# A change to a kernel

A Trainium2 kernel in raw Bass. Each change is traced through the code before it is run; then its result is given, and at the end why.

## The inputs

From the reference program:

~~~python
kernel_name = 'mk_seq_postln_d1_jaxref_r4_e7b352'
~~~

The reference program's inputs, by name, type and shape:

~~~text
L0_attn_x: float32 [1, 4096, 256]
L0_attn_time_decay: float32 [256]
L0_attn_time_first: float32 [256]
L0_attn_time_mix_k: float32 [1, 1, 256]
L0_attn_time_mix_v: float32 [1, 1, 256]
L0_attn_time_mix_r: float32 [1, 1, 256]
L0_attn_Wk: float32 [256, 256]
L0_attn_Wv: float32 [256, 256]
L0_attn_Wr: float32 [256, 256]
L0_attn_Wo: float32 [256, 256]
L0_ffn_w_gate: int32 [768, 256]
L0_ffn_w_up: int32 [768, 256]
L0_ffn_w_down: int32 [256, 768]
~~~

## The kernel

This version passes the check below. Parts that the changes do not touch are left out, as marked.

~~~python
import concourse.bass as bass
from concourse import mybir
from contextlib import ExitStack
def rwkv_swiglu_kernel(nc: bass.Bass, xT: bass.AP, x: bass.AP, params: bass.AP, wk: bass.AP, wv: bass.AP,
                       wr: bass.AP, wo: bass.AP, wg: bass.AP, wu: bass.AP, wd: bass.AP, out: bass.AP):
    f32 = mybir.dt.float32
    f32r = mybir.dt.float32r
    i32 = mybir.dt.int32
    ALU = mybir.AluOpType
    ACT = mybir.ActivationFunctionType
    P = 128
    T, C = x.shape
    H = wd.shape[0]
    N = 512
    NC = T // N + 1
    CH = C // P
    NT = N // P
    NM = H // P
    NP = NM - 2
    NH = 3
    SCALE = 1.0 / 127.0
    EPS = 1e-5
    EXACT = 4096.0
    START = -1e38
    DECAY, FIRST, MIX = 0, 1, 2
    K, V, R = range(3)
    IN_NEW, IN_OLD, OUT = range(3)
    NW = 3
    CAP = 30.0
# ... lines 30 to 33 left out
    with ctx:
        def sb(name, shape, dt=f32):
            return ctx.enter_context(nc.sbuf_tensor(name, shape, dt))
        def ps(name, shape):
            return ctx.enter_context(nc.psum_tensor(name, shape, f32))
        def sem(name):
            return ctx.enter_context(nc.semaphore(name))
        xt = sb("xt", [P, CH, N + 1])
# ... lines 42 to 68 left out
        mix = sb("mix", [P, 2, 3, CH, N])
        pmax = sb("pmax", [P, CH, N + 1])
        state = sb("state", [P, 2, CH, N + 1])
# ... lines 72 to 96 left out
        res2 = sb("res2", [P, NT, C])
        stats2 = sb("stats2", [P, NT, 6])
        mv2 = sb("mv2", [P, NT, 2])
        lnv2 = sb("lnv2", [P, NT])
        rstd2 = sb("rstd2", [P, NT])
# ... lines 102 to 125 left out
        xt_in = sem("xt_in")
        xt2_in = sem("xt2_in")
# ... lines 128 to 130 left out
        stored = sem("stored")
# ... lines 132 to 147 left out
        num_ready_dve = sem("num_ready_dve")
# ... lines 149 to 154 left out
        dx_scaled = sem("dx_scaled")
# ... lines 156 to 158 left out
        v_ready = sem("v_ready")
# ... lines 160 to 165 left out
        state_carried = sem("state_carried")
# ... lines 167 to 169 left out
        den_ready = sem("den_ready")
        num_parts = sem("num_parts")
        ln_ready = sem("ln_ready")
        rec_ready = sem("rec_ready")
        recv_ready = sem("recv_ready")
        gated = sem("gated")
        rwkv_ready = sem("rwkv_ready")
# ... lines 177 to 182 left out
        shift1_ready = sem("shift1_ready")
# ... lines 184 to 197 left out
        mv2_ready = sem("mv2_ready")
        lnv2_ready = sem("lnv2_ready")
        rstd2_ready = sem("rstd2_ready")
        shift2_ready = sem("shift2_ready")
        y_ready = sem("y_ready")
        stored_tail = sem("stored_tail")
        y_upper_ready = sem("y_upper_ready")
# ... lines 205 to 207 left out
        def first(c):
            return isinstance(c, int) and c == 0
        def last(c):
            return isinstance(c, int) and c == NC - 1
        def steps(c):
            return N // 2 if isinstance(c, int) and c in (0, NC - 1) else N
        def start(c):
            return 0 if first(c) else c * N - N // 2
        def xt_of(c):
            return xt2 if isinstance(c, int) and c == 2 else xt
        def x1_of(c):
            return x1_last if last(c) else x1
        def gate_bank(c):
            return bank_c if last(c) else bank_a
        def up_bank(c):
            return bank_d if last(c) else bank_b
        def halved(c):
            return N // steps(c)
        def lows_ahead(c):
            return c * NP if first(c) else c * NP + (NM - NP)
        def place(c, i):
            return (1, 0, 2)[i] if isinstance(c, int) and c == 2 else i
        @block.sync
        def _(sp):
            def rows(c):
                return bass.ds(0 if first(c) else c * NT - NT // 2, steps(c) // P)
            def load_xt(c):
                if isinstance(c, int) and c == 3:
                    sp.wait_ge(last_steps_done, 1)
                    sp.wait_ge(r1_mixed, CH)
                elif not (isinstance(c, int) and c < 3):
                    sp.wait_ge(mixed, (c - 2) * (3 * CH))
                sp.dma_start(xt_of(c)[:, :, 0:steps(c) + 1],
                             xT_v[:, :, bass.ds(start(c), steps(c) + 1)]).then_inc(xt2_in if isinstance(c, int) and c == 2
                                                                                     else xt_in, 16)
            def load_xrow(c):
                if not first(c):
                    sp.wait_ge(res1_ready, c * 2)
                sp.dma_start(xrow[:, 0:steps(c) // P, :],
                             x_v[:, rows(c), :]).then_inc(xrow_in, 16)
            def store(c):
                sp.wait_ge(y_ready, c * NT + NT)
                sp.dma_start(out_v[:, rows(c), :], y[:, 0:steps(c) // P, :]).then_inc(stored, 16)
            def store_lower():
                c = NC - 2
                sp.wait_ge(y_ready, c * NT + 2)
                sp.dma_start(out_v[:, bass.ds(c * NT - NT // 2, 2), :], y[:, 0:2, :]).then_inc(stored_tail, 16)
            def store_upper():
                c = NC - 2
                sp.wait_ge(y_ready, c * NT + 3)
                sp.wait_ge(y_upper_ready, 1)
                sp.dma_start(out_v[:, bass.ds(c * NT - NT // 2 + 2, 2), :], y[:, 2:4, :]).then_inc(stored_tail, 16)
            def store_last(q):
                c = NC - 1
                sp.wait_ge(y_last_ready, q + 1)
                sp.dma_start(out_v[:, bass.ds(c * NT - NT // 2 + q, 1), :], y_last[:, q:q + 1, :]).then_inc(stored_tail, 16)
            sp.dma_start(xt0[:, 0, :], xT_v[:, 0, 0:steps(0) + 1]).then_inc(xt00_in, 16)
            sp.dma_start(xt0[:, 1, :], xT_v[:, 1, 0:steps(0) + 1]).then_inc(xt01_in, 16)
            sp.dma_start(wkT[:, 1, :], wk[P:2 * P, :]).then_inc(wk1_in, 16)
            load_xt(1)
            sp.dma_start(wg_i[:, :, :], wg.rearrange("(h p) n -> p h n", p=P)).then_inc(wg_in, 16)
            sp.dma_start(wu_i[:, :, :], wu.rearrange("(h p) n -> p h n", p=P)).then_inc(wu_in, 16)
            sp.dma_start(wd_i[:, :, :], wd.rearrange("(m p) c -> p m c", p=P)).then_inc(wd_in, 16)
            sp.dma_start(woT[:, :, :], wo.rearrange("(h p) d -> p h d", p=P)).then_inc(wo_in, 16)
            load_xrow(0)
            load_xt(2)
# ... lines 274 to 277 left out
            def store_and_loads(j):
                store(j - 2)
                load_xrow(j + 1)
                load_xt(j + 3)
            store_and_loads(2)
            with sp.Fori(3, NC - 4) as j:
                store_and_loads(j)
            store_and_loads(NC - 4)
            store(NC - 5)
            load_xrow(NC - 2)
            store(NC - 4)
            load_xrow(NC - 1)
            store(NC - 3)
            store_lower()
            store_upper()
            store_last(0)
            store_last(1)
            sp.wait_ge(stored, 16 * (NC - 2))
            sp.wait_ge(stored_tail, 4 * 16)
        @block.gpsimd
        def _(pool):
            def diff(c, h):
                if h == 0:
                    if c == 2:
                        pool.wait_ge(xt2_in, 16)
                    else:
                        pool.wait_ge(xt_in, (c if c < 2 else c - 1) * 16)
                n = steps(c)
                nc.gpsimd.tensor_tensor(dx[:, h, 0:n], xt_of(c)[:, h, 1:n + 1], xt_of(c)[:, h, 0:n],
                                        ALU.subtract).then_inc(dx_ready, 1)
            def mixing(c, s, i, h, count=1):
                pool.wait_ge(dx_scaled, (c - 1) * (3 * CH) + (place(c, i) * CH + h + 1))
                n = steps(c)
                nc.gpsimd.tensor_tensor(mix[:, s, i, h, 0:n], mix[:, s, i, h, 0:n], xt_of(c)[:, h, 0:n],
                                        ALU.add).then_inc(mixed, count)
            def den_sum(c, h):
                pool.wait_ge(bb_ready, c * CH + (h + 1))
                pool.wait_ge(wts_ready, c * (NW * CH) + (NW * h + NW))
                pool.wait_ge(rwkv_ready, c)
                n = steps(c)
                nc.gpsimd.tensor_tensor(den[:, h, 0:n], wts[:, OUT, h, 0:n], state[:, 1, h, 0:n],
                                        ALU.add).then_inc(den_ready, 1)
            def out_arg(c, h):
                pool.wait_ge(gap_ready, c * CH + (h + 1))
                n = steps(c)
                nc.gpsimd.tensor_scalar(wts[:, OUT, h, 0:n], gap[:, h, 0:n], par[:, FIRST, h:h + 1], CAP, ALU.add,
                                        ALU.min).then_inc(out_arg_ready, 1)
            def carry_max(c):
                pool.wait_ge(gap_ready, (c - 1) * CH + CH)
                n = steps(c - 1)
                nc.gpsimd.tensor_copy(pmax[:, :, 0:1], pmax[:, :, n:n + 1]).then_inc(pmax_carried, 1)
            def carry_state(c):
                pool.wait_ge(num_ready_dve, c)
                n = steps(c - 1)
                nc.gpsimd.tensor_copy(state[:, :, :, 0:1], state[:, :, :, n:n + 1]).then_inc(state_carried, 1)
            def norm2_upper(q):
                pool.wait_ge(rstd2_ready, NC - 1)
                pool.wait_ge(stored, (NC - 2) * 16)
                nc.gpsimd.tensor_scalar(y[:, q, :], res2[:, q, :], mv2[:, q, 0:1], rstd2[:, q:q + 1],
                                        ALU.subtract, ALU.mult).then_inc(y_upper_ready, 1)
            def low_part(c, m):
                pool.wait_ge(hhi_ready, c * NM + (m + 1))
                if not first(c):
                    pool.wait_ge(ffn_ready, c * 2)
                n = steps(c)
                nc.gpsimd.tensor_tensor(hlo[:, m, 0:n], hid[:, m % NH, 0:n], hhi[:, m, 0:n].bitcast(f32),
                                        ALU.subtract).then_inc(hlo_ready, 1)
            def mix_chunk(c, s, which=range(3)):
                for i in which:
                    for h in range(CH):
                        mixing(c, s, i, h)
            def diffs(c):
                for h in range(CH):
                    diff(c, h)
            def round_(j, s, ffn, ahead):
                if not last(j) and j > 1:
                    den_sum(j, 0)
                    den_sum(j, 1)
                if ffn:
                    for m in range(NM if j == 1 else NP):
                        low_part(j - 1, m)
                        if j == 1 and m == 1:
                            mixing(2, 0, V, 1)
                            den_sum(1, 0)
                        if j == 1 and m == 2:
                            den_sum(1, 1)
                if not last(j):
                    carry_state(j + 1)
                if ahead:
                    if j == 1:
                        pool.wait_ge(dx_scaled, 2 * (3 * CH))
                        pool.wait_ge(k2_mixed, CH)
                        diffs(3)
                    pool.wait_ge(rwkv_ready, j + 1)
                    if j == 1:
                        mixing(2, 0, R, 0)
                        mixing(2, 0, R, 1, CH + 1)
                    else:
                        diffs(j + 2)
                    mix_chunk(j + 2, s, [K, V] if j == 1 else range(3))
                if not last(j):
                    out_arg(j + 1, 0)
                    out_arg(j + 1, 1)
                    if not last(j + 1):
                        carry_max(j + 2)
                if j == 1:
                    mix_chunk(3, s, [R])
            nc.gpsimd.memset(ident[:, :], 0.0).then_inc(ident_zero, 1)
            pool.wait_ge(ident_zero, 1)
            nc.gpsimd.affine_select(out=ident[:, :], in_=ident[:, :], compare_op=ALU.not_equal, fill=1.0, base=0,
                                    pattern=[[-1, P]], channel_multiplier=1).then_inc(ident_ready, 1)
            for h in range(CH):
                pool.wait_ge(r0_scaled, h + 1)
                nc.gpsimd.tensor_tensor(mix0[:, R, h, :], mix0[:, R, h, :], xt0[:, h, 0:steps(0)],
                                        ALU.add).then_inc(r0_mixed, 1)
            pool.wait_ge(par_in, 16)
            out_arg(0, 0)
            diffs(1)
            out_arg(0, 1)
            carry_max(1)
            pool.wait_ge(rwkv_ready, 1)
            for w_out, w_int, w_in, w_ready in ((wg_r, wg_i, wg_in, wg_ready), (wu_r, wu_i, wu_in, wu_ready),
                                                (wd_r, wd_i, wd_in, wd_ready)):
                pool.wait_ge(w_in, 16)
                nc.gpsimd.tensor_copy(w_out[:, :, :], w_int[:, :, :]).then_inc(w_ready, 1)
            carry_state(1)
            out_arg(1, 0)
            out_arg(1, 1)
            carry_max(2)
            pool.wait_ge(dx_scaled, 3 * CH)
            for h in range(CH):
                pool.wait_ge(r1_mixed, h + 1)
                diff(2, h)
            mixing(2, 0, V, 0)
            pool.wait_ge(wide_ready, 1)
            any_wide = pool.value_load(wide[0:1, 0:1], min_val=0, max_val=1)
            with pool.If(any_wide == 1):
                pool.wait_ge(squares_ready, 6)
                pool.wait_ge(wg_ready, 1)
                pool.wait_ge(wu_ready, 1)
                for w_int, w_f32 in ((wg_i, wg_f), (wu_i, wu_f), (wd_i, wd_f)):
                    nc.gpsimd.tensor_copy(w_f32, w_int[:, :, :]).then_inc(ffn_w_f32_ready, 1)
            round_(1, 1, True, True)
# ... lines 421 to 429 left out
        def _(sc):
# ... lines 431 to 438 left out
            def scale_dx(c, s, i, h, count=1):
                sc.wait_ge(dx_ready, (c - 1) * CH + (h + 1))
                if not (isinstance(c, int) and c < 3):
                    sc.wait_ge([k_ready, v_ready, r_ready][i], (c - 1) * CH)
                n = steps(c)
                nc.scalar.activation(mix[:, s, i, h, 0:n], dx[:, h, 0:n], ACT.Copy,
                                     scale=par[:, MIX + i, h:h + 1]).then_inc(dx_scaled, count)
            def scale_chunk(c, s, which=range(3)):
                for i in which:
                    for h in range(CH):
                        scale_dx(c, s, i, h)
            def norm1(c):
                if last(c):
                    return
                sc.wait_ge(shift1_ready, c + 1)
                sc.wait_ge(x1T_ready, c * CH)
                sc.wait_ge(res2_ready, c * 2)
                for q in range(steps(c) // P):
                    nc.scalar.activation(x1_of(c)[:, q, :], res1[:, q, :], ACT.Identity, bias=shift1[:, q:q + 1],
                                         scale=rstd1[:, q:q + 1]).then_inc(x1_ready, halved(c))
            def norm2(c, rows):
                if 0 in rows:
                    sc.wait_ge(shift2_ready, c + 1)
                    if first(c):
                        sc.wait_ge(mixed, 3 * CH)
                        sc.wait_ge(k2_mixed, CH)
                    if not first(c):
                        sc.wait_ge(stored, c * 16)
                for q in rows:
                    nc.scalar.activation(y[:, q, :], res2[:, q, :], ACT.Identity, bias=shift2[:, q:q + 1],
                                         scale=rstd2[:, q:q + 1]).then_inc(y_ready, halved(c))
            def log_den(c):
                sc.wait_ge(den_ready, c * CH + CH)
                n = steps(c)
                nc.scalar.activation(den[:, :, 0:n], den[:, :, 0:n], ACT.Ln, scale=2.0).then_inc(ln_ready, 1)
            def reciprocal(c):
                sc.wait_ge(ln_ready, c + 1)
                n = steps(c)
                nc.scalar.activation(den[:, :, 0:n], den[:, :, 0:n], ACT.Exp, scale=-1.0).then_inc(rec_ready, 1)
            def receptance(c):
                sc.wait_ge(r_ready, c * CH + CH)
                if not first(c):
                    sc.wait_ge(gated, c)
                n = steps(c)
                nc.scalar.activation(recv[:, :, 0:n], bank_c[:, :, 0:n], ACT.Tanh, scale=0.5).then_inc(recv_ready, 1)
            def rstd(c, mv, lnv, rs, mv_ready, lnv_ready, rstd_ready):
                sc.wait_ge(mv_ready, c * NT + NT)
                nt = steps(c) // P
                nc.scalar.activation(lnv[:, 0:nt], mv[:, 0:nt, 1], ACT.Ln, bias=eps[:, 0:1]).then_inc(lnv_ready, 1)
                sc.wait_ge(lnv_ready, c + 1)
                nc.scalar.activation(rs[:, 0:nt], lnv[:, 0:nt], ACT.Exp, scale=-0.5).then_inc(rstd_ready, 1)
            def rstd_row(c, q, mv, lnv, rs, mv_ready, lnv_ready, rstd_ready):
                sc.wait_ge(mv_ready, c * NT + 2 * (q + 1))
                nc.scalar.activation(lnv[:, q:q + 1], mv[:, q:q + 1, 1], ACT.Ln,
                                     bias=eps[:, 0:1]).then_inc(lnv_ready, 1)
                sc.wait_ge(lnv_ready, c + q + 1)
                nc.scalar.activation(rs[:, q:q + 1], lnv[:, q:q + 1], ACT.Exp, scale=-0.5).then_inc(rstd_ready, 1)
            def x1_high(c, h):
                sc.wait_ge(x1T_ready, c * CH + (h + 1))
                if not first(c):
                    sc.wait_ge(up_ready, c * NM)
                n = steps(c)
                nc.scalar.activation(x1hi[:, h, 0:n], bank_b[:, h, 0:n], ACT.Copy).then_inc(x1hi_ready, 1)
            def silu(c, m):
                sc.wait_ge(gate_ready, c * NM + (m + 1))
                if not (first(c) and m < 2):
                    sc.wait_ge(hid_ready, c * NM + (m - 1))
                n = steps(c)
                nc.scalar.activation(act[:, m % 2, 0:n], gate_bank(c)[:, m % 2, 0:n], ACT.Silu,
                                     scale=SCALE).then_inc(act_ready, 1)
            def hid_high(c, m):
                sc.wait_ge(hid_ready, c * NM + (m + 1))
                if not first(c):
                    sc.wait_ge(ffn_ready, c * 2)
                n = steps(c)
                nc.scalar.activation(hhi[:, m, 0:n], hid[:, m % NH, 0:n], ACT.Copy).then_inc(hhi_ready, 1)
            def round_(j, s, ahead, nxt):
                sc.preload_act_table_set("silu_and_others")
                row_at = {1: 0, 2: 1, 3: 2, 4: 3} if not (isinstance(j, int) and j < 2) else {}
                for m in range(NM):
                    silu(j - 1, m)
                    if m == 0 and not (isinstance(j, int) and j == 1):
                        receptance(j)
                    if m == 1 and isinstance(j, int) and j == 1:
                        scale_dx(2, 0, V, 1)
                    if m == 3:
                        hid_high(j - 1, m - 1)
                    if m in row_at and row_at[m] < steps(j - 2) // P:
                        norm2(j - 2, [row_at[m]])
                    if m not in (0, 3) and not (last(j) and m == NM - 1):
                        hid_high(j - 1, m - 1)
                    if m == 2 and isinstance(j, int) and j == 1:
                        receptance(j)
                sc.preload_act_table_set("natural_log_exp_and_others")
                log_den(j)
                if not last(j):
                    hid_high(j - 1, NM - 1)
                reciprocal(j)
                if last(j):
                    hid_high(j - 1, NM - 2)
                    hid_high(j - 1, NM - 1)
                if isinstance(j, int) and j == 1:
                    scale_dx(2, 0, R, 0, CH + 1)
                    scale_dx(2, 0, R, 1)
                if ahead:
                    scale_chunk(j + 2, s)
                first_norm(j, nxt)
# ... lines 546 to 570 left out
            def weights(c, h, which=range(NW)):
                for i in which:
                    weight(c, i, h)
# ... lines 574 to 608 left out
            round_(NC - 2, 1, False, True)
            round_(NC - 1, 0, False, False)
            sc.preload_act_table_set("silu_and_others")
            for m in range(NM):
                silu(NC - 1, m)
                if m > 0:
                    hid_high(NC - 1, m - 1)
            sc.preload_act_table_set("natural_log_exp_and_others")
            rstd(NC - 2, mv2, lnv2, rstd2, mv2_ready, lnv2_ready, rstd2_ready)
            norm2(NC - 2, range(3))
            rstd_row(NC - 1, 0, mv2_last, lnv2_last, rstd2_last, mv2_ready, lnv2_ready, rstd2_ready)
            rstd_row(NC - 1, 1, mv2_last, lnv2_last, rstd2_last, mv2_ready, lnv2_ready, rstd2_ready)
        @block.vector
        def _(dve):
            def running_max(c, h):
                dve.wait_ge(k_ready, c * CH + (h + 1))
                if not first(c):
                    dve.wait_ge(pmax_carried, c)
                n = steps(c)
# ... lines 628 to 630 left out
            def gaps(c, h):
                dve.wait_ge(pmax_ready, c * CH + (h + 1))
                n = steps(c)
                nc.vector.tensor_tensor(gap[:, h, 0:n], bank_a[:, h, 0:n], pmax[:, h, 0:n],
                                        ALU.subtract).then_inc(gap_ready, 1)
            def exp_args(c, h, which=(IN_NEW, IN_OLD)):
                dve.wait_ge(gap_ready, c * CH + (h + 1))
                n = steps(c)
                for i in which:
                    nc.vector.tensor_scalar(wts[:, i, h, 0:n], gap[:, h, 0:n], decay[:, h:h + 1], 0.0, ALU.add,
                                            ALU.max if i == IN_OLD else ALU.min).then_inc(args_ready, 1)
            def weights_there(c, h):
                dve.wait_ge(wts_ready, c * (NW * CH) + (NW * h + 2))
            def scan_bb(c, h):
                weights_there(c, h)
                if not first(c):
                    dve.wait_ge(state_carried, c)
                n = steps(c)
                nc.vector.tensor_tensor_scan(state[:, 1, h, 1:n + 1], wts[:, IN_OLD, h, 0:n], wts[:, IN_NEW, h, 0:n],
                                             state[:, 1, h, 0:1], ALU.mult, ALU.add).then_inc(bb_ready, 1)
            def new_kv(c, h):
                dve.wait_ge(v_ready, c * CH + (h + 1))
                n = steps(c)
                nc.vector.tensor_tensor(kv[:, h, 0:n], wts[:, IN_NEW, h, 0:n], bank_d[:, h, 0:n],
                                        ALU.mult).then_inc(kv_ready, 1)
            def scan_aa(c, h):
                dve.wait_ge(kv_ready, c * CH + (h + 1))
                n = steps(c)
                nc.vector.tensor_tensor_scan(state[:, 0, h, 1:n + 1], wts[:, IN_OLD, h, 0:n], kv[:, h, 0:n],
                                             state[:, 0, h, 0:1], ALU.mult, ALU.add).then_inc(aa_ready, 1)
            def den_sum(c):
                dve.wait_ge(bb_ready, c * CH + CH)
                dve.wait_ge(wts_ready, c * (NW * CH) + NW * CH)
                if not first(c):
                    dve.wait_ge(rwkv_ready, c)
                n = steps(c)
                nc.vector.tensor_tensor(den[:, :, 0:n], wts[:, OUT, :, 0:n], state[:, 1, :, 0:n],
                                        ALU.add).then_inc(den_ready, CH)
            def num_new(c):
                dve.wait_ge(wts_ready, c * (NW * CH) + NW * CH)
                if not first(c):
                    dve.wait_ge(rwkv_ready, c)
                n = steps(c)
                nc.vector.tensor_tensor(num[:, :, 0:n], wts[:, OUT, :, 0:n], bank_d[:, :, 0:n],
                                        ALU.mult).then_inc(num_parts, 1)
            def numerator(c):
                dve.wait_ge(num_parts, c + 1)
                dve.wait_ge(aa_ready, c * CH + CH)
                n = steps(c)
                nc.vector.tensor_tensor(num[:, :, 0:n], num[:, :, 0:n], state[:, 0, :, 0:n],
                                        ALU.add).then_inc(num_ready_dve, 1)
            def gate_num(c):
                dve.wait_ge(num_ready_dve, c + 1)
                dve.wait_ge(recv_ready, c + 1)
                n = steps(c)
                nc.vector.scalar_tensor_tensor(out=num[:, :, 0:n], in0=recv[:, :, 0:n], scalar=1.0, in1=num[:, :, 0:n],
                                               op0=ALU.add, op1=ALU.mult).then_inc(gated, 1)
# ... lines 688 to 695 left out
            def row_stats(c, res, stats, res_ready, stats_ready, tiles=None):
                for q in tiles or range(steps(c) // P):
                    if q % 2 == 0:
                        dve.wait_ge(res_ready, c * 2 + halved(c) * (q // 2 + 1))
                    nc.vector.bn_stats(stats[:, q, :], res[:, q, :]).then_inc(stats_ready, halved(c))
            def mean_var(c, stats, mv, mv_ready):
                for q in range(steps(c) // P):
                    nc.vector.bn_aggr(mv[:, q, :], stats[:, q, :]).then_inc(mv_ready, halved(c))
# ... lines 704 to 712 left out
            def residual1_row(c, q):
                dve.wait_ge(attn_ready, c * 2 + q + 1)
                nc.vector.tensor_tensor(res1[:, q, :], attn[:, 2 * q, :], xrow[:, q, :], ALU.add).then_inc(res1_ready, 1)
            def residual2_row(c, q):
                dve.wait_ge(ffn_ready, c * 2 + q + 1)
                nc.vector.scalar_tensor_tensor(out=res2_last[:, q, :], in0=ffn[:, 2 * q, :], scalar=SCALE * SCALE,
                                               in1=x1_last[:, q, :], op0=ALU.mult, op1=ALU.add).then_inc(res2_ready, 1)
            def stats_row(c, q, res, stats, mv, res_ready, stats_ready, mv_ready):
                dve.wait_ge(res_ready, c * 2 + q + 1)
                nc.vector.bn_stats(stats[:, q, :], res[:, q, :]).then_inc(stats_ready, 2)
                dve.wait_ge(stats_ready, c * NT + 2 * (q + 1))
                nc.vector.bn_aggr(mv[:, q, :], stats[:, q, :]).then_inc(mv_ready, 2)
            def norm_row(c, q, out, res, mv, rs, rstd_ready, ready, count):
                dve.wait_ge(rstd_ready, c + q + 1)
                nc.vector.tensor_scalar(out[:, q, :], res[:, q, :], mv[:, q, 0:1], rs[:, q:q + 1],
                                        ALU.subtract, ALU.mult).then_inc(ready, count)
            def norm_rows(c, out, res, mv, rs, rstd_ready, ready, count):
                dve.wait_ge(rstd_ready, c + 1)
                for q in range(steps(c) // P):
                    nc.vector.tensor_scalar(out[:, q, :], res[:, q, :], mv[:, q, 0:1], rs[:, q:q + 1],
                                            ALU.subtract, ALU.mult).then_inc(ready, count)
            def shift_rows1(c):
                dve.wait_ge(rstd1_ready, c + 1)
                nt = steps(c) // P
                nc.vector.scalar_tensor_tensor(out=shift1[:, 0:nt], in0=mv1[:, 0:nt, 0], scalar=-1.0, in1=rstd1[:, 0:nt],
                                               op0=ALU.mult, op1=ALU.mult).then_inc(shift1_ready, 1)
            def x1_low(c, h):
                dve.wait_ge(x1hi_ready, c * CH + (h + 1))
                if not first(c):
                    dve.wait_ge(up_ready, c * NM)
                n = steps(c)
                nc.vector.tensor_tensor(x1lo[:, h, 0:n], bank_b[:, h, 0:n], x1hi[:, h, 0:n].bitcast(f32),
                                        ALU.subtract).then_inc(x1lo_ready, 1)
            def product(c, m):
                dve.wait_ge(act_ready, c * NM + (m + 1))
# ... lines 748 to 753 left out
                nc.vector.tensor_tensor(hid[:, m % NH, 0:n], up_bank(c)[:, m % 2, 0:n], act[:, m % 2, 0:n],
                                        ALU.mult).then_inc(hid_ready, 1)
            def low_part(c, m):
                dve.wait_ge(hhi_ready, c * NM + (m + 1))
                if not first(c):
                    dve.wait_ge(ffn_ready, c * 2)
                n = steps(c)
                nc.vector.tensor_tensor(hlo[:, m, 0:n], hid[:, m % NH, 0:n], hhi[:, m, 0:n].bitcast(f32),
                                        ALU.subtract).then_inc(hlo_last_ready, 1)
            def split_last():
                c = NC - 1
                m = NM - 1
                n = steps(c)
                dve.wait_ge(hid_ready, c * NM + NM)
                dve.wait_ge(ffn_ready, c * 2)
                nc.vector.tensor_copy(hhi[:, m, 0:n], hid[:, m % NH, 0:n]).then_inc(hhi_last_ready, 1)
                dve.wait_ge(hhi_last_ready, 1)
                nc.vector.tensor_tensor(hlo[:, m, 0:n], hid[:, m % NH, 0:n], hhi[:, m, 0:n].bitcast(f32),
                                        ALU.subtract).then_inc(hlo_last_ready, 1)
            def residual2(c, banks=range(2)):
                if not first(c) and not last(c):
                    dve.wait_ge(y_ready, c * NT)
                for b in banks:
                    dve.wait_ge(ffn_ready, c * 2 + halved(c) * (b + 1))
                    nc.vector.scalar_tensor_tensor(out=(res2_last if last(c) else res2)[:, 2 * b:2 * b + 2, :], in0=ffn[:, 2 * b:2 * b + 2, :],
                                                   scalar=SCALE * SCALE, in1=x1_of(c)[:, 2 * b:2 * b + 2, :],
                                                   op0=ALU.mult, op1=ALU.add).then_inc(res2_ready, halved(c))
            def shift_rows2(c):
                dve.wait_ge(rstd2_ready, c + 1)
                nt = steps(c) // P
                nc.vector.scalar_tensor_tensor(out=shift2[:, 0:nt], in0=mv2[:, 0:nt, 0], scalar=-1.0, in1=rstd2[:, 0:nt],
                                               op0=ALU.mult, op1=ALU.mult).then_inc(shift2_ready, 1)
            def round_(j, ffn, nxt):
                def hidden(m):
                    if ffn:
                        product(j - 1, m)
# ... lines 790 to 881 left out
            def mix_r1(h):
                dve.wait_ge(dx_ready, h + 1)
                nc.vector.scalar_tensor_tensor(out=mix[:, 1, R, h, :], in0=dx[:, h, :], scalar=par[:, MIX + R, h:h + 1],
                                               in1=xt[:, h, 0:N], op0=ALU.mult, op1=ALU.add).then_inc(r1_mixed, 1)
            def mix_k2(h):
                dve.wait_ge(dx_ready, CH + h + 1)
                nc.vector.scalar_tensor_tensor(out=mix[:, 0, K, h, :], in0=dx[:, h, :], scalar=par[:, MIX + K, h:h + 1],
                                               in1=xt2[:, h, 0:N], op0=ALU.mult, op1=ALU.add).then_inc(k2_mixed, 1)
# ... lines 890 to 896 left out
            def wide_flag():
                dve.wait_ge(out_of_range_total, 1)
                nc.vector.tensor_scalar(wide[:, :], bank_b[0:1, 1, 0:1], 1.0, None, ALU.min).then_inc(wide_ready, 1)
            def begin_recurrence(c):
                scan_bb(c, 0)
                new_kv(c, 0)
            def norm_stats1(c):
                residual1_stats(c)
                dve.wait_ge(stats1_ready, c * NT + NT)
                mean_var(c, stats1, mv1, mv1_ready)
# ... lines 907 to 911 left out
            def mix0_step(i, h):
                dve.wait_ge(dx0_ready, h + 1)
                nc.vector.scalar_tensor_tensor(out=mix0[:, i, h, :], in0=dx0[:, h, :],
                                               scalar=par[:, MIX + i, h:h + 1], in1=xt0[:, h, 0:steps(0)],
                                               op0=ALU.mult, op1=ALU.add).then_inc(kv0_mixed, 1)
# ... lines 917 to 936 left out
            for j in range(3, NC - 2):
                round_(j, True, True)
            round_(NC - 2, True, True)
            round_(NC - 1, True, False)
            for m in range(NM):
                product(NC - 1, m)
                if m in (1, 2, 3, 4):
                    row_stats(NC - 2, res2, stats2, res2_ready, stats2_ready, [m - 1])
            dve.wait_ge(stats2_ready, (NC - 1) * NT)
            split_last()
            mean_var(NC - 2, stats2, mv2, mv2_ready)
            residual2_row(NC - 1, 0)
            shift_rows2(NC - 2)
            stats_row(NC - 1, 0, res2_last, stats2, mv2_last, res2_ready, stats2_ready, mv2_ready)
            residual2_row(NC - 1, 1)
            stats_row(NC - 1, 1, res2_last, stats2, mv2_last, res2_ready, stats2_ready, mv2_ready)
            norm_row(NC - 1, 0, y_last, res2_last, mv2_last, rstd2_last, rstd2_ready, y_last_ready, 1)
            norm_row(NC - 1, 1, y_last, res2_last, mv2_last, rstd2_last, rstd2_ready, y_last_ready, 1)
        @block.tensor
        def _(pe):
            def keep_warm(bank, times):
                for _ in range(times):
                    nc.tensor.matmul(bank[:, 0, 0:C], zeros[:, 0:P], zeros[:, :], start=True, stop=True)
            def project(c, s, i, halves=range(CH)):
                w, bank, ready = ((wkT, bank_a, k_ready), (wvT, bank_d, v_ready), (wrT, bank_c, r_ready))[i]
                if isinstance(c, int) and c == 1:
                    pe.wait_ge(r1_mixed, CH)
                elif isinstance(c, int) and c == 2 and i == K:
                    pe.wait_ge(k2_mixed, CH)
                else:
                    pe.wait_ge(mixed, (c - 2) * (3 * CH) + (place(c, i) + 1) * CH)
                n = steps(c)
                if i == K:
                    pe.wait_ge(gap_ready, c * CH)
                    if not (isinstance(c, int) and c < 2):
                        pe.wait_ge(res2_ready, (c - 1) * 2)
                elif i == V:
                    pe.wait_ge(num_parts, c)
                for d in halves:
                    if i == R:
                        pe.wait_ge(recv_ready, c)
                    for h in range(CH):
                        mm = nc.tensor.matmul(bank[:, d, 0:n], w[:, h, d * P:(d + 1) * P], mix[:, s, i, h, 0:n],
                                              start=(h == 0), stop=(h == CH - 1))
                    mm.then_inc(ready, 1)
            def project_first(i):
                w, bank, ready = ((wkT, bank_a, k_ready), (wvT, bank_d, v_ready), (wrT, bank_c, r_ready))[i]
                n = steps(0)
                for h in range(CH):
                    if i == K:
                        pe.wait_ge(wk0_in if h == 0 else wk1_in, 16)
                    pe.wait_ge(r0_mixed if i == R else kv0_mixed, h + 1 if i == R else i * CH + h + 1)
                    for d in range(CH):
                        mm = nc.tensor.matmul(bank[:, d, 0:n], w[:, h, d * P:(d + 1) * P], mix0[:, i, h, 0:n],
                                              start=(h == 0), stop=(h == CH - 1))
                        if h == CH - 1:
                            mm.then_inc(ready, 1)
            def project_last_step(i, halves=range(CH)):
                w, bank = ((wkT, bank_a), (wvT, bank_d), (wrT, bank_c))[i]
                pe.wait_ge(xt_in, 16)
                if i == K:
                    pe.wait_ge(gap_ready, CH)
                elif i == V:
                    pe.wait_ge(num_parts, 1)
                else:
                    pe.wait_ge(recv_ready, 1)
                for d in halves:
                    for h in range(CH):
                        mm = nc.tensor.matmul(bank[:, d, :], w[:, h, d * P:(d + 1) * P], xt[:, h, 0:N],
                                              start=(h == 0), stop=False)
                if i == V and halves[-1] == CH - 1:
                    mm.then_inc(last_steps_done, 1)
            def project_change(i, halves=range(CH)):
                w, bank, ready = ((wkT, bank_a, k_ready), (wvT, bank_d, v_ready), (wrT, bank_c, r_ready))[i]
                for d in halves:
                    for h in range(CH):
                        pe.wait_ge(dx_scaled, i * CH + h + 1)
                        mm = nc.tensor.matmul(bank[:, d, :], w[:, h, d * P:(d + 1) * P], mix[:, 1, i, h, :],
                                              start=False, stop=(h == CH - 1))
                    mm.then_inc(ready, 1)
            def attention_out(c):
                pe.wait_ge(rwkv_ready, c + 1)
                if not first(c):
                    pe.wait_ge(hid_ready, c * NM)
                for q in range(steps(c) // P):
                    for h in range(CH):
                        mm = nc.tensor.matmul(attn[:, 2 * q if last(c) else q, :], rwkv[:, h, q * P:(q + 1) * P], woT[:, h, :],
                                              start=(h == 0), stop=(h == CH - 1))
                    if last(c):
                        mm.then_inc(attn_ready, 1)
                    elif q % 2 == 1:
                        mm.then_inc(attn_ready, halved(c))
            def transpose_x1_last():
                c = NC - 1
# ... lines 1031 to 1044 left out
            def gate_up(c, tiles, full):
                if 0 in tiles:
                    if first(c):
                        pe.wait_ge(gap_ready, 2 * CH)
                    elif not last(c):
                        pe.wait_ge(gap_ready, c * CH + 2 * CH)
                for m in tiles:
                    for w, bank, ready in ((wg_f if full else wg_r, gate_bank(c), gate_ready),
                                           (wu_f if full else wu_r, up_bank(c), up_ready)):
                        if not (first(c) and m < 2):
                            pe.wait_ge(act_ready if ready is gate_ready else hid_ready, c * NM + (m - 1))
                        for part, part_ready in ((x1hi, x1hi_ready), (x1lo, x1lo_ready)):
                            for h in range(CH):
                                if m == 0 and ready is gate_ready:
                                    pe.wait_ge(part_ready, c * CH + (h + 1))
                                xp = part[:, h, 0:steps(c)]
                                if full:
                                    xp = xp.bitcast(f32)
                                mm = nc.tensor.matmul(bank[:, m % 2, 0:steps(c)], w[:, h, m * P:(m + 1) * P], xp,
                                                      start=(h == 0 and part is x1hi),
                                                      stop=(h == CH - 1 and part is x1lo))
                        mm.then_inc(ready, 1)
            def down(c, tiles, full):
                w = wd_f if full else wd_r
                if 0 in tiles:
                    if last(c):
                        pe.wait_ge(res2_ready, c * 2)
                    else:
                        pe.wait_ge(act_ready, c * NM + NM)
                for m in tiles:
                    pe.wait_ge(hhi_ready, c * NM + (m + 1))
                    if first(c) or m < NP:
                        pe.wait_ge(hlo_ready, lows_ahead(c) + (m + 1))
                    else:
                        pe.wait_ge(hlo_last_ready, (c - 1) * (NM - NP) + (m - NP + 1))
                    for q in range(steps(c) // P):
                        for part in (hhi, hlo):
                            hp = part[:, m, q * P:(q + 1) * P]
                            mm = nc.tensor.matmul(ffn[:, q, :], hp.bitcast(f32) if full else hp, w[:, m, :],
                                                  start=(m == 0 and q % 2 == 0 and part is hhi),
                                                  stop=(m == NM - 1 and part is hlo), skip_group_check=True)
                        if m == NM - 1 and q % 2 == 1:
                            mm.then_inc(ffn_ready, halved(c))
            def down_last(full):
                c = NC - 1
                w = wd_f if full else wd_r
                pe.wait_ge(res2_ready, c * 2)
                for q, tiles in ((0, range(5)), (1, range(3)), (0, range(5, NM)), (1, range(3, NM))):
                    for m in tiles:
                        if m < NM - 1:
                            pe.wait_ge(hhi_ready, c * NM + (m + 1))
                            pe.wait_ge(hlo_ready, lows_ahead(c) + (m + 1))
                        else:
                            pe.wait_ge(hhi_last_ready, 1)
                            pe.wait_ge(hlo_last_ready, (c - 1) * (NM - NP) + 1)
                        for part in (hhi, hlo):
                            hp = part[:, m, q * P:(q + 1) * P]
                            mm = nc.tensor.matmul(ffn[:, 2 * q, :], hp.bitcast(f32) if full else hp, w[:, m, :],
                                                  start=(m == 0 and part is hhi),
                                                  stop=(m == NM - 1 and part is hlo), skip_group_check=True)
                    if m == NM - 1:
                        mm.then_inc(ffn_ready, 1)
            def ffn_products(j, full):
                if full:
                    pe.wait_ge(ffn_w_f32_ready, 3)
                gate_up(j - 1, range(2), full)
                if isinstance(j, int) and j == 1:
                    project(1, 1, R)
                gate_up(j - 1, range(2, NM), full)
                if last(j):
                    down(j - 1, range(NM // 2), full)
                    attention_out(j)
                    down(j - 1, range(NM // 2, NM), full)
                elif isinstance(j, int) and j == NC:
                    down_last(full)
                elif isinstance(j, int) and j == 1:
                    down(0, range(2), full)
                    project(2, 0, V)
                    down(0, range(2, NM), full)
                else:
                    down(j - 1, range(NM), full)
            def round_(j, s, ffn, nxt, full=False):
                if ffn:
                    ffn_products(j, full)
                if first(j):
                    project_last_step(K)
                    project_change(K)
                    project_last_step(V, [0])
                    pe.wait_ge(wo_in, 16)
                if not last(j):
                    attention_out(j)
                if first(j):
                    project_last_step(V, [1])
                    project_change(V, [0])
                    pe.wait_ge(out_of_range_ready, 1)
                    nc.tensor.matmul(bank_b[0:1, 1, 0:1], ones[:, :], out_of_range[:, :],
                                     start=True, stop=True).then_inc(out_of_range_total, 1)
                    project_change(V, [1])
                    pe.wait_ge(ident_ready, 1)
                    pe.wait_ge(wide_ready, 1)
                    return
                if nxt and not first(j):
                    project(j + 1, s, K)
                    if not (isinstance(j, int) and j == 1):
                        project(j + 1, s, V)
                if last(j + 1):
                    project(j + 1, s, R)
                if isinstance(j, int) and j == 1:
                    project(j + 1, s, R, [0])
                if last(j):
                    pe.wait_ge(recv_ready, NC)
                    transpose_x1_last()
                    return
                transpose_x1(j)
                if nxt and not first(j) and not last(j + 1):
                    project(j + 1, s, R, [1] if isinstance(j, int) and j == 1 else range(CH))
# ... lines 1161 to 1186 left out
def kernel(**inputs):
# ... lines 1188 to 1205 left out
    args = [nc.dram_tensor(k, v.shape, mybir.dt.from_np(v.dtype), kind="ExternalInput").ap()
            for k, v in arrays.items()]
    out = nc.dram_tensor("out", x.shape, mybir.dt.float32, kind="ExternalOutput").ap()
# ... lines 1209 to 1212 left out
~~~

## The check

Each version is built for the chip and then run in the instruction-level simulator with its race detector on. The run must end, and the outputs must be finite and agree with the reference within bounds. A version can fail by a data race, a semaphore race, a deadlock, NaN or inf, wrong values, a read of memory that it has not written, or a refusal by the build. The simulator fills memory that was never written with NaN and refuses most reads of bytes that still belong to an earlier tile.

## Change 1, to the kernel above

~~~diff
--- before.py
+++ after.py
@@ -254,8 +254,7 @@
                 sp.dma_start(out_v[:, bass.ds(c * NT - NT // 2, 2), :], y[:, 0:2, :]).then_inc(stored_tail, 16)
             def store_upper():
                 c = NC - 2
-                sp.wait_ge(y_ready, c * NT + 3)
-                sp.wait_ge(y_upper_ready, 1)
+                sp.wait_ge(y_upper_ready, 2)
                 sp.dma_start(out_v[:, bass.ds(c * NT - NT // 2 + 2, 2), :], y[:, 2:4, :]).then_inc(stored_tail, 16)
             def store_last(q):
                 c = NC - 1
@@ -288,8 +287,8 @@
             store(NC - 4)
             load_xrow(NC - 1)
             store(NC - 3)
+            store_upper()
             store_lower()
-            store_upper()
             store_last(0)
             store_last(1)
             sp.wait_ge(stored, 16 * (NC - 2))
@@ -357,7 +356,6 @@
                     for m in range(NM if j == 1 else NP):
                         low_part(j - 1, m)
                         if j == 1 and m == 1:
-                            mixing(2, 0, V, 1)
                             den_sum(1, 0)
                         if j == 1 and m == 2:
                             den_sum(1, 1)
@@ -371,9 +369,11 @@
                     pool.wait_ge(rwkv_ready, j + 1)
                     if j == 1:
                         mixing(2, 0, R, 0)
-                        mixing(2, 0, R, 1, CH + 1)
+                        mixing(2, 0, R, 1, 2 * CH + 1)
                     else:
                         diffs(j + 2)
+                    if j == 1:
+                        pool.wait_ge(shift1_ready, 2)
                     mix_chunk(j + 2, s, [K, V] if j == 1 else range(3))
                 if not last(j):
                     out_arg(j + 1, 0)
@@ -408,7 +408,6 @@
             for h in range(CH):
                 pool.wait_ge(r1_mixed, h + 1)
                 diff(2, h)
-            mixing(2, 0, V, 0)
             pool.wait_ge(wide_ready, 1)
             any_wide = pool.value_load(wide[0:1, 0:1], min_val=0, max_val=1)
             with pool.If(any_wide == 1):
@@ -462,6 +461,7 @@
                     if first(c):
                         sc.wait_ge(mixed, 3 * CH)
                         sc.wait_ge(k2_mixed, CH)
+                        sc.wait_ge(v_ready, 3 * CH)
                     if not first(c):
                         sc.wait_ge(stored, c * 16)
                 for q in rows:
@@ -530,8 +530,10 @@
                     if m == 2 and isinstance(j, int) and j == 1:
                         receptance(j)
                 sc.preload_act_table_set("natural_log_exp_and_others")
+                if isinstance(j, int) and j == 1:
+                    hid_high(0, NM - 1)
                 log_den(j)
-                if not last(j):
+                if not last(j) and not (isinstance(j, int) and j == 1):
                     hid_high(j - 1, NM - 1)
                 reciprocal(j)
                 if last(j):
@@ -615,7 +617,7 @@
                     hid_high(NC - 1, m - 1)
             sc.preload_act_table_set("natural_log_exp_and_others")
             rstd(NC - 2, mv2, lnv2, rstd2, mv2_ready, lnv2_ready, rstd2_ready)
-            norm2(NC - 2, range(3))
+            norm2(NC - 2, range(2))
             rstd_row(NC - 1, 0, mv2_last, lnv2_last, rstd2_last, mv2_ready, lnv2_ready, rstd2_ready)
             rstd_row(NC - 1, 1, mv2_last, lnv2_last, rstd2_last, mv2_ready, lnv2_ready, rstd2_ready)
         @block.vector
@@ -760,6 +762,11 @@
                 n = steps(c)
                 nc.vector.tensor_tensor(hlo[:, m, 0:n], hid[:, m % NH, 0:n], hhi[:, m, 0:n].bitcast(f32),
                                         ALU.subtract).then_inc(hlo_last_ready, 1)
+            def norm2_row(q):
+                dve.wait_ge(rstd2_ready, NC - 1)
+                dve.wait_ge(stored, (NC - 2) * 16)
+                nc.vector.tensor_scalar(y[:, q, :], res2[:, q, :], mv2[:, q, 0:1], rstd2[:, q:q + 1],
+                                        ALU.subtract, ALU.mult).then_inc(y_upper_ready, 1)
             def split_last():
                 c = NC - 1
                 m = NM - 1
@@ -943,10 +950,11 @@
                 if m in (1, 2, 3, 4):
                     row_stats(NC - 2, res2, stats2, res2_ready, stats2_ready, [m - 1])
             dve.wait_ge(stats2_ready, (NC - 1) * NT)
+            mean_var(NC - 2, stats2, mv2, mv2_ready)
             split_last()
-            mean_var(NC - 2, stats2, mv2, mv2_ready)
+            shift_rows2(NC - 2)
+            norm2_row(2)
             residual2_row(NC - 1, 0)
-            shift_rows2(NC - 2)
             stats_row(NC - 1, 0, res2_last, stats2, mv2_last, res2_ready, stats2_ready, mv2_ready)
             residual2_row(NC - 1, 1)
             stats_row(NC - 1, 1, res2_last, stats2, mv2_last, res2_ready, stats2_ready, mv2_ready)
@@ -991,27 +999,25 @@
                                               start=(h == 0), stop=(h == CH - 1))
                         if h == CH - 1:
                             mm.then_inc(ready, 1)
-            def project_last_step(i, halves=range(CH)):
+            def project_last_step(c, i, halves=range(CH)):
                 w, bank = ((wkT, bank_a), (wvT, bank_d), (wrT, bank_c))[i]
-                pe.wait_ge(xt_in, 16)
+                pe.wait_ge(xt_in if c == 1 else xt2_in, 16)
                 if i == K:
                     pe.wait_ge(gap_ready, CH)
-                elif i == V:
-                    pe.wait_ge(num_parts, 1)
                 else:
-                    pe.wait_ge(recv_ready, 1)
+                    pe.wait_ge(num_parts, c)
                 for d in halves:
                     for h in range(CH):
-                        mm = nc.tensor.matmul(bank[:, d, :], w[:, h, d * P:(d + 1) * P], xt[:, h, 0:N],
+                        mm = nc.tensor.matmul(bank[:, d, :], w[:, h, d * P:(d + 1) * P], xt_of(c)[:, h, 0:N],
                                               start=(h == 0), stop=False)
-                if i == V and halves[-1] == CH - 1:
+                if c == 1 and i == V and halves[-1] == CH - 1:
                     mm.then_inc(last_steps_done, 1)
-            def project_change(i, halves=range(CH)):
+            def project_change(c, s, i, halves=range(CH)):
                 w, bank, ready = ((wkT, bank_a, k_ready), (wvT, bank_d, v_ready), (wrT, bank_c, r_ready))[i]
                 for d in halves:
                     for h in range(CH):
-                        pe.wait_ge(dx_scaled, i * CH + h + 1)
-                        mm = nc.tensor.matmul(bank[:, d, :], w[:, h, d * P:(d + 1) * P], mix[:, 1, i, h, :],
+                        pe.wait_ge(dx_scaled, (c - 1) * (3 * CH) + place(c, i) * CH + h + 1)
+                        mm = nc.tensor.matmul(bank[:, d, :], w[:, h, d * P:(d + 1) * P], mix[:, s, i, h, :],
                                               start=False, stop=(h == CH - 1))
                     mm.then_inc(ready, 1)
             def attention_out(c):
@@ -1110,7 +1116,13 @@
                 gate_up(j - 1, range(2), full)
                 if isinstance(j, int) and j == 1:
                     project(1, 1, R)
-                gate_up(j - 1, range(2, NM), full)
+                if isinstance(j, int) and j == 1:
+                    gate_up(0, range(2, 4), full)
+                    project_last_step(2, V, [0])
+                    gate_up(0, range(4, NM), full)
+                    project_last_step(2, V, [1])
+                else:
+                    gate_up(j - 1, range(2, NM), full)
                 if last(j):
                     down(j - 1, range(NM // 2), full)
                     attention_out(j)
@@ -1119,27 +1131,29 @@
                     down_last(full)
                 elif isinstance(j, int) and j == 1:
                     down(0, range(2), full)
-                    project(2, 0, V)
-                    down(0, range(2, NM), full)
+                    project_change(2, 0, V, [0])
+                    down(0, range(2, 4), full)
+                    project_change(2, 0, V, [1])
+                    down(0, range(4, NM), full)
                 else:
                     down(j - 1, range(NM), full)
             def round_(j, s, ffn, nxt, full=False):
                 if ffn:
                     ffn_products(j, full)
                 if first(j):
-                    project_last_step(K)
-                    project_change(K)
-                    project_last_step(V, [0])
+                    project_last_step(1, K)
+                    project_change(1, 1, K)
+                    project_last_step(1, V, [0])
                     pe.wait_ge(wo_in, 16)
                 if not last(j):
                     attention_out(j)
                 if first(j):
-                    project_last_step(V, [1])
-                    project_change(V, [0])
+                    project_last_step(1, V, [1])
+                    project_change(1, 1, V, [0])
                     pe.wait_ge(out_of_range_ready, 1)
                     nc.tensor.matmul(bank_b[0:1, 1, 0:1], ones[:, :], out_of_range[:, :],
                                      start=True, stop=True).then_inc(out_of_range_total, 1)
-                    project_change(V, [1])
+                    project_change(1, 1, V, [1])
                     pe.wait_ge(ident_ready, 1)
                     pe.wait_ge(wide_ready, 1)
                     return
~~~

### Trace

1. The hunks in order.
   - `store_upper` waits only on `y_upper_ready` 2, and SP issues it before `store_lower`.
   - GpSimd loses both `mixing(2, 0, V, ·)` calls. `mixing(2, 0, R, 1)` counts 2*CH+1, and a wait on `shift1_ready` 2 precedes the K/V mixes of chunk 3.
   - `norm2(0)` gains `v_ready` 3*CH.
   - ScalarE runs `hid_high(0, NM-1)` before `log_den(1)`, and the tail `norm2` covers rows 0 and 1.
   - VectorE gains `norm2_row(2)` into `y[:, 2, :]`. `mean_var(NC-2)` and `shift_rows2(NC-2)` move.
   - PE: `project_last_step` takes c, and `project_change` takes c and s. V of chunk 2 becomes wv·xt2 plus wv·mix in `bank_d`, split around `gate_up(0)` and `down(0)`.

2. Tail store. Is any `y_ready` wait left without its increment? `norm2(NC-2, range(2))` brings `y_ready` to (NC-2)*NT+2. `store_lower` asks for exactly that, and the old +3 wait is gone. `residual2` asks only c*NT for c up to NC-2. No printed wait asks for more.

3. `y_upper_ready` now has two incrementers, GpSimd's `norm2_upper` and VectorE's `norm2_row(2)`, each +1. Could one engine alone meet the wait? The wait is for 2, the sum of both, so neither order releases it early. The call to `norm2_upper` is in a left-out line; the old `range(3)` together with a store of rows 2:4 leaves row 3 to it. `stored_tail` still gets lower, upper and two last stores, 4*16.

4. `norm2_row(2)` operands. It reads res2, mv2 and rstd2. `rstd2_ready` >= NC-1 follows `rstd(NC-2)`, which waited for all of mv2. The res2 rows were covered by `row_stats` waits on `res2_ready`. It overwrites y row 2 after `stored` >= (NC-2)*16, the full total of stores 0 to NC-3, so no partial DMA count can pass it. The op is the same `tensor_scalar` with two fp32 [P,1] scalars that GpSimd uses, and is legal on VectorE.

5. Can VectorE stall for ever in the tail? It issues `mean_var`, `split_last`, `shift_rows2`, then `norm2_row(2)`. ScalarE's `rstd(NC-2)` comes after silu and `hid_high(NC-1, ≤NM-2)`, which need only products already issued. `store(NC-3)` needs `norm2(NC-3)`, issued in ScalarE's `round_(NC-1)`. PE's `down_last` gets `hlo_last_ready` from `split_last`, before the new wait. There is no cycle.

6. Is the earlier `mean_var` safe against old readers of mv2? `residual2(NC-2)` waited `y_ready` (NC-2)*NT, so `norm2(NC-3)` is complete. That waited `shift2_ready`, which followed both the Ln read and the shift read of the old mv2. stats2 is complete by the wait on `stats2_ready` (NC-1)*NT. The later `stats_row` write into stats2 comes after `shift_rows2`, whose wait implies `mv2_ready`, so the aggregation reads have finished.

7. `mixed` count for chunk 2, CH=2. Old: V0 1, V1 1, R0 1, R1 3, total 6. New: R0 1, R1 5, total 6. `project(2, 0, R)` waits (0)+(2+1)*2 = 6. Chunk 3 K waits 6+2 = 8, and `load_xt(4)` waits 12. With R1 alone the count is 5, so 6 still requires both operations.

8. `dx_scaled` at chunk 2. Base is 6 and place(2,V)=0, so `project_change(2,0,V)` waits 7 and 8. The printed `scale_dx(2,0,V,1)` at m==1 gives the 8; the V,0 call is left out but was what the old `mixing(2,0,V,0)` waited for at 7. R0 adds 3, making 11, and `mixing(2,0,R,0)` waits 6+4+1 = 11. Chunk 1 gives `i*CH+h+1`, as before.

9. Value. `project_last_step(2,V)` starts with `start=(h == 0)` over wv·xt2 and leaves the group open; `project_change` adds wv·(dx·mix) with `start=False`. Since GpSimd no longer adds xt2 into mix, xt2 is counted once. `mix_k2` reads the same `xt2[:, h, 0:N]`, so offsets match, and both operands fit the unchanged fp32 scheme of chunk 1.

10. PSUM. Does anything clear the open group's bits? The Trainium skill's PSUM page says a starting matmul clears the whole 2 KiB bank over the quadrants written. `bank_d[:, d, :]` is 512 fp32, one bank per half. Between the parts PE runs `gate_up(0)` into `bank_a` and `bank_b`, and `down(0)` into ffn. ffn is gated by `act_ready` NM and makes K wait on `res2_ready`, which places it with `bank_a`. Nothing printed starts a group in `bank_d`.

11. Old readers of `bank_d`: `new_kv(1)` and `num_new(1)`. `pe.wait_ge(num_parts, c)` with c=2 requires `num_new(1)`, the same threshold as the removed `project(2,0,V)`. The wait now sits between `gate_up` tiles 3 and 4. If VectorE issued `num_new(1)` only after product(0,4) this would be a cycle; those `round_` lines are left out. What is visible is that GpSimd runs `den_sum(1, ·)`, needing the same wts, after tiles 1 and 2. That fits an early `num_new` but does not prove it.

12. xt2 lifetime. PE now reads xt2 until `project_last_step(2,V,[1])`. `norm2(0)` waited `mixed` and `k2_mixed`, consistent with y sharing xt2's bytes. The new `v_ready` 3*CH = 6 is reached only by `project_change(2,0,V,[1])`. The Trainium skill's TensorE page says matmuls complete in program order, so all xt2 reads are over. That PE work is in round 1, and `norm2(0)` is in ScalarE round 2, so the wait is reachable.

13. mix slot 0 V is next written by chunk 4, where `scale_dx` waits `v_ready` (4-1)*2 = 6, after the last read. `last_steps_done` is incremented only for c==1, once, so `load_xt(3)` is not released by anything else. xt2 is read after `xt2_in` 16.

14. `hid_high(0, NM-1)` before `log_den(1)`. Could VectorE need ln before its last product? `ln_ready` is consumed only by `reciprocal`, which already followed this `hid_high`. The order of `hhi_ready` increments is unchanged, and `den_ready` comes from GpSimd tiles 1 and 2.

15. GpSimd's wait on `shift1_ready` 2. It needs `shift_rows1(1)`, hence rstd1 on ScalarE and `attention_out(1)`. Carry_max(2), carry_state(2), the R mixes and diffs(3) precede the wait, so PE's `project(2,0,R,[0])` and ScalarE's `scale_chunk(3)` are fed. Of GpSimd's `round_` for j = 1, only `out_arg(2)`, `carry_max(3)` and the chunk 3 mixes are held. A cycle would need ScalarE to take the OUT weights of chunk 2 before rstd of chunk 1. `first_norm` is left out; its name and its place after `scale_chunk` suggest the norm comes first.

16. Weighing. Counts, overwrites and bank use all close on printed lines. The remaining exposure is a deadlock through the two moved or added waits of steps 11 and 15, both turning on left-out lines. The riskiest new access is PE's late read of xt2, closed by `sc.wait_ge(v_ready, 3 * CH)`. The forecast is that the version passes.

Verdict before the run: it passes the check (chance of passing: 80 in 100).

### Result

The version failed with a data race.

~~~text
RaceCondition: Single-core race (core 0)
WRITE(state) without proper synchronization with prior op READ(state) which is Pool instruction #28, but this WRITE is only synchronized with Pool instructions through #27.
Prior Instruction I-225 :  PL TensorTensor wait:S[rwkv_ready]>=1 out=[dt.float32@den_set+512:[[1024, 128], [1, 512]]] in=[dt.float32@wts_set+2560:[[3072, 128], [1, 512]], dt.float32@state_set+1539:[[2052, 128], [1, 512]]] op=AluOpType.add  update:S[den_ready]++1
Current Instruction I-233 :  PL TensorCopy wait:S[num_ready_dve]>=2 out=[dt.float32@state_set:[[2052, 128], [513, 4]]] in=[dt.float32@state_set+512:[[2052, 128], [513, 4]]]  update:S[state_carried]++1
~~~

## Trying a fix

The message names two GpSimd instructions. Pool #28, I-225, adds into `den_set+512` and reads state from 1539 = 3*513, so it is `den_sum(1, 1)`. I-233 is `carry_state(2)`: it waits for `num_ready_dve` 2 and writes column 0 of every state row, also read by #28. Issue order on Pool does not prove that read complete, and `numerator(1)` needs no `den_ready`. Before the change, `low_part(0, NM - 1)` waited for `hhi_ready` NM, and that `hid_high` followed `log_den(1)`, which waits for `den_ready` 4. Moving `hid_high(0, NM - 1)` before `log_den(1)` cut this chain. A repair must make the carry wait for both denominator sums. `den_ready` c*CH says so directly and keeps the hoist; it also orders `scan_bb(2)` through `state_carried`.

~~~diff
--- before.py
+++ after.py
@@ -327,4 +327,5 @@
                 nc.gpsimd.tensor_copy(pmax[:, :, 0:1], pmax[:, :, n:n + 1]).then_inc(pmax_carried, 1)
             def carry_state(c):
+                pool.wait_ge(den_ready, c * CH)
                 pool.wait_ge(num_ready_dve, c)
                 n = steps(c - 1)
~~~

For c = 2 the new threshold is 4: two counts from chunk 0 and two from Pool's earlier sums. Those sums precede the carry, so the wait adds no cycle; at c = 1, `rwkv_ready` 1 likely already implies the count of 2. Later increments follow the carry or `state_carried`, so no semaphore race is expected. Remaining risk is another ordering that the hoist or the removed V mixes carried, and the left-out lines of steps 11 and 15. Chance of passing: 77 in 100.

The patched version passed the check.

The run confirms that the direct wait removes the race, and it showed no further fault; the patched version was not run on a chip. The patch cures the fault and keeps the early `hid_high(0, NM-1)` and the rest of the change. It adds the wait at each `carry_state`, though only c = 2 was reported; whether the others need it turns on left-out lines. The change's other hunks were not tested one by one.

## Why change 1 failed

The rule that decides is the message's: between two Pool compute instructions like these, a WRITE must be synchronized with the prior READ, even on one engine. Before the change the order came indirectly. `sc.wait_ge(den_ready, c * CH + CH)` stood in front of the `hhi_ready` increment that GpSimd's last `low_part` of chunk 0 awaits, and the carry follows that call.

On a chip likely only the checker objects. Both instructions start at partition 0, and the Trainium skill's GPSIMD page says a core starts the next instruction as soon as it finishes its share of the present one, so each core has finished its own reads. Not run.

The trace in hindsight. The forecast was wrong. Step 14 had the right lines, "`hid_high(0, NM-1)` before `log_den(1)`", but asked only who consumes `ln_ready`, whether the increment order of `hhi_ready` changed and where `den_ready` comes from. It looked for a deadlock and for a changed count. It did not ask what a waiter on `hhi_ready` NM had learned from the wait that used to stand in front of the increment.

Printed code would have shown it. `round_` on GpSimd issues `den_sum(1, 1)` at m == 2, further `low_part` calls, then `carry_state(j + 1)`, whose only wait is on `num_ready_dve`.

Step 16 then said that "Counts, overwrites and bank use all close on printed lines", although the overwrite of `state` by `carry_state(2)` was never tested; step 15 named that call only for its place before a wait. The deadlocks feared in steps 11 and 15 did not appear in the patched version, which keeps those waits.

To carry over. When an increment is moved ahead of a wait on its own engine, list every waiter on that semaphore and check which later reads and writes relied on the wait being implied, same-engine reads and writes included.
